# A change to a kernel

A Trainium2 kernel in raw Bass. Each change is traced through the code before it is run; then its result is given, and at the end why.

## The inputs

From the reference program:

~~~python
kernel_name = 'mk_gps_d1_gnn_r32_1caf4e'
~~~

The reference program's inputs, by name, type and shape:

~~~text
x: float32 [3125, 256]
src: int32 [50000]
dst: int32 [50000]
edge_attr_128: float32 [50000, 128]
L0_gnn_W_edge: float32 [128, 256]
L0_gnn_b_edge: float32 [256]
L0_gnn_W1: float32 [256, 256]
L0_gnn_b1: float32 [256]
L0_gnn_W2: float32 [256, 256]
L0_gnn_b2: float32 [256]
L0_gnn_eps: float32 []
L0_gnn_gamma: float32 [256]
L0_gnn_beta: float32 [256]
L0_mix_Wq: float32 [256, 256]
L0_mix_Wkv: float32 [512, 256]
L0_mix_Wproj: float32 [256, 256]
L0_mix_bproj: float32 [256]
L0_ffn_Wr: float32 [256, 8]
L0_ffn_br: float32 [8]
L0_ffn_ln_g: float32 [8, 256]
L0_ffn_ln_b: float32 [8, 256]
L0_ffn_W1: float32 [8, 256, 1024]
L0_ffn_b1: float32 [8, 1024]
L0_ffn_W2: float32 [8, 1024, 256]
L0_ffn_b2: float32 [8, 256]
~~~

## The kernel

This version passes the check below. Parts that the changes do not touch are left out, as marked.

~~~python
import concourse.bass as bass
from concourse import mybir
from contextlib import ExitStack
F32 = mybir.dt.float32
F32R = mybir.dt.float32r
I32 = mybir.dt.int32
ALU = mybir.AluOpType
ACT = mybir.ActivationFunctionType
AX = mybir.AxisListType
PE = mybir.EngineType.PE
DVE = mybir.EngineType.DVE
ACT_ENGINE = mybir.EngineType.Activation
POOL = mybir.EngineType.Pool
P = 128
NODES, DIM = 3125, 256
EDGES, EDGE_DIM = 50000, 128
EXPERTS, HIDDEN = 8, 1024
HEAD_DIM = 32
HALVES = DIM // P
TILE = 125
TILES = NODES // TILE
CHUNK_TILES = 5
CHUNKS = TILES // CHUNK_TILES
GT = 6
GROUP = GT * P
GROUPS = -(-EDGES // GROUP)
TAIL = EDGES - (GROUPS - 1) * GROUP
PAIRS = GT // 2
# ... lines 29 to 35 stand in the diff
COL_CHUNKS = -(-NODES // COLS)
NODES_PAD = COLS * COL_CHUNKS
H_COLS = NODES_PAD + WINDOW
SLOTS = (2 * NODES + EXPERTS * (P - 1)) // P
LIST = P // 2
MAIN = SLOTS - 4
TOKS = 4
# ... lines 43 to 49 stand in the diff
LN_EPS = 1e-5
DMA_ROWS = 112
assert GROUPS % 2 == 0 and SLOTS <= LIST and MAIN % TOKS == 0 and CHUNKS % 2 == 1 and 2 * (TILES + COL_CHUNKS) + 2 == GROUPS
class Chain:
    def __init__(self, eng, sem, base=0):
        self.eng, self.sem, self.base, self.n = eng, sem, base, 0
# ... lines 56 to 59 left out
def build(nc, a, out):
    with ExitStack() as ctx:
        def sb(name, shape, dt=F32):
            return ctx.enter_context(nc.sbuf_tensor(name, shape, dt))
        def sem(name):
# ... lines 65 to 70 stand in the diff
        hT_offset = next_offset()
        hT = sb("hT", [P, HALVES, H_COLS])
        qT = sb("qT", [P, HALVES, NODES_PAD])
# ... lines 74 to 80 stand in the diff
                n *= d
            v = t[:, lo:lo + n]
            if len(dims) == 2:
                v = v.rearrange("p (a b) -> p a b", b=dims[1])
            if len(dims) == 3:
                v = v.rearrange("p (a b c) -> p a b c", b=dims[1], c=dims[2])
# ... lines 87 to 94 stand in the diff
        w_natural = view(work, 6144, 8, DIM)
        z1 = view(work, 0, 2, HALVES, COLS)
        y_cur = view(work, 0, 2, HALVES, CHUNK_TILES * TILE)
        xn_cur = view(work, 2560, 2, CHUNK_TILES, DIM)
        xnT = view(work, 5120, 4 * CHUNK_TILES, TILE).rearrange("p (u t h) c -> p u t h c", u=2, h=HALVES)
        ob = view(work, 6400, 2, 2 * CHUNK_TILES, P)
        oa = view(work, 0, 2, 2 * CHUNK_TILES, P)
        rt = view(work, 0, 6, TILES, EXPERTS)
        oh = work[:, 5120:5120 + 4 * CHUNK_TILES * LIST].rearrange("p (u s t c) -> p u s t c", u=2, s=2, t=CHUNK_TILES)
        tok = view(work, 0, TOKS, DIM)
# ... lines 105 to 112 stand in the diff
        hidT_hi = nc.alloc_sbuf_tensor_at("hidT_hi", [P, HIDDEN // P, P], F32R, offset=work_offset + 4 * 6144)
        hidT_lo = nc.alloc_sbuf_tensor_at("hidT_lo", [P, HIDDEN // P, P], F32R, offset=work_offset + 4 * 7168)
        early = wts[:, 5376:]
# ... lines 116 to 120 left out
        qn = view(early, 2304, HALVES, COLS)
        dinv = view(early, 3200, 2, HALVES, COLS)
        relT = sb("relT", [P, GROUPS, GT])
        srcT = sb("srcT", [P, GROUPS, GT], I32)
        idx_cur = sb("idx_cur", [P, GT], I32)
# ... lines 126 to 129 left out
        eaT = sb("eaT", [P, 2, GT, P])
# ... lines 131 to 189 left out
        x_in = [sem(f"x_in{c}") for c in range(CHUNKS)]
# ... lines 191 to 217 left out
        xg_in = [[sem(f"xg_in{u}_{q}") for q in range(PAIRS)] for u in range(NB)]
# ... lines 219 to 221 left out
        sums_done = sem("sums_done")
# ... lines 223 to 244 left out
        ao_ps = sem("ao_ps")
# ... lines 246 to 260 left out
        y_sum = sem("y_sum")
        y_T = sem("y_T")
        x1_ready = sem("x1_ready")
        x1_stats = sem("x1_stats")
        x1_stored = sem("x1_stored")
# ... lines 266 to 270 left out
        tk_ready = sem("tk_ready")
# ... lines 272 to 283 left out
        oa_ready = sem("oa_ready")
        list_step = sem("list_step")
# ... lines 286 to 297 stand in the diff
        tok_in = [sem(f"tok_in{i}") for i in range(TOKS)]
        tok_T = sem("tok_T")
# ... lines 300 to 307 left out
        y_ps = sem("y_ps")
# ... lines 309 to 316 left out
        def experts_of(engine, j, n):
            return nc.values_load_multi_w_load_instructions(ej_i[0:1, bass.ds(j + 3, n)], engines=(engine,), min_val=0,
                                                            max_val=EXPERTS - 1)[1]
# ... lines 320 to 322 left out
        def load_edges(sp, g, n, u, fresh):
            if not fresh:
                sp.wait_ge(eaT_ps, n - 1)
            rows = a["edge_attr_128"][bass.ds(g * GROUP, GROUP), :].rearrange("(p j) d -> p (j d)", j=GT)
            sp.dma_start(ea[:, u].rearrange("p j d -> p (j d)"), rows).then_inc(ea_in[u], 16)
        def load_tail(sp, n, u, passes):
# ... lines 329 to 334 left out
            rows = a["edge_attr_128"][start:start + full * GT, :].rearrange("(p j) d -> p (j d)", j=GT)
            sp.dma_start(ea[0:full, u].rearrange("p j d -> p (j d)"), rows).then_inc(ea_in[u], 16)
        def transpose_edges(pe, n, r, u, fresh=False):
# ... lines 338 to 343 left out
        def embed_edges(pe, n, u, fresh=False):
            pe.wait_ge(eaT_ready, n + 1)
            for q in range(PAIRS):
                if not fresh:
                    pe.wait_ge(sums_done, PAIRS * (n - 1) + q + 1)
# ... lines 349 to 353 left out
        def aggregate(pe, n, u, fresh=False):
# ... lines 355 to 358 left out
            for j in range(GT):
                if j % 2 == 0:
                    pe.wait_ge(msg_ready, PAIRS * n + j // 2 + 1)
# ... lines 362 to 365 left out
        def copy_edges(act, n, u, fresh, alone=0):
            act.wait_ge(eaT_ps, n + 1)
            if not fresh:
                act.wait_ge(e_ready, PAIRS * (n - 1 + alone))
            nc.scalar.copy(eaT[:, u].rearrange("p (b k) c -> p b (k c)", b=2), eaT_out).then_inc(eaT_ready, 1)
        def relu_messages(act, n, u):
            for q in range(PAIRS):
                act.wait_ge(sums_done, PAIRS * n + q + 1)
                nc.scalar.activation(msg[:, u, 2 * q:2 * q + 2], msg[:, u, 2 * q:2 * q + 2], ACT.Relu
                                     ).then_inc(msg_ready, 1)
        def mark_window(dve, g, u):
            nc.vector.tensor_tensor(onehot[:, u], iota_f[:].unsqueeze(1).to_broadcast([P, GT, P]),
                                    relT[:, bass.ds(g, 1)].rearrange("p a j -> p (a j)").unsqueeze(2).to_broadcast([P, GT, P]),
                                    ALU.is_equal).then_inc(onehot_ready, 1)
        def add_nodes(dve, n, r, b, u):
            for q in range(PAIRS):
                dve.wait_ge(e_ready, PAIRS * n + q + 1)
                dve.wait_ge(xg_in[b][q], 32 * (r + 1))
                nc.vector.tensor_tensor(msg[:, u, 2 * q:2 * q + 2],
                                        bank[2 + q][:].rearrange("p (k c) -> p k c", k=2),
                                        xg[b][:, 2 * q:2 * q + 2], ALU.add).then_inc(sums_done, 1)
        def add_window(dve, n, start, mixed, fresh=False):
# ... lines 388 to 391 left out
            w = hT[:, :, bass.ds(start, WINDOW)]
            nc.vector.tensor_tensor(w, bank[5][:, 0:HALVES * P].rearrange("p (h c) -> p h c", h=HALVES),
                                    w, ALU.add).then_inc(agg_read, 1)
        def mixed_by(n):
# ... lines 396 to 414 stand in the diff
                for d, s in node_rows(a["x"], xs[:, c * CHUNK_TILES:(c + 1) * CHUNK_TILES], c):
                    sp.dma_start(s, d).then_inc(x_in[c], 16)
# ... lines 417 to 423 left out
            for c in range(1, CHUNKS):
# ... lines 425 to 427 left out
            loads = [
                (eps1[:], a["L0_gnn_eps"].partition_broadcast(P)),
                (wr[:], a["L0_ffn_Wr"].rearrange("(k p) e -> p k e", p=P)),
                (br[:], a["L0_ffn_br"].partition_broadcast(P)),
            ]
            for n, name in enumerate(("L0_gnn_b1", "L0_gnn_b2", "L0_gnn_gamma", "L0_gnn_beta", "L0_mix_bproj")):
# ... lines 434 to 440 left out
                    sp.dma_start(s, d).then_inc(consts_in, 16)
            for c in range(CHUNKS):
# ... lines 443 to 458 stand in the diff
                with sp.Fori(0, WINDOWS) as w:
                    n0 = (w + 1) * GROUPS
                    with sp.Fori(0, GROUPS - 1) as g:
                        load_edges(sp, g, n0 + g + 1, 0, False)
                    load_tail(sp, n0 + GROUPS, 0, w + 1)
# ... lines 464 to 469 stand in the diff
                sp.wait_ge(x1_ready, 3 * c + 3)
                for d, s in node_rows(acc_table, xs[:, bass.ds(c * CHUNK_TILES, CHUNK_TILES)], c):
                    sp.dma_start(d, s).then_inc(x1_stored, 16)
                sp.wait_ge(tk_ready, c + 1)
                for d, s in node_rows(token_table, xn_cur[:, u], c):
# ... lines 475 to 496 stand in the diff
                sp.wait_ge(acc_in, 16 * SLOTS)
            with sp.Else():
                sp.nop()
# ... lines 500 to 504 left out
        def _(pool):
# ... lines 506 to 517 left out
            for b in range(P // HEAD_DIM):
                s = slice(b * HEAD_DIM, (b + 1) * HEAD_DIM)
# ... lines 520 to 533 left out
            for c in range(2):
                pool.wait_ge(rows_stored[c], 32 * ((CHUNKS + 1 - c) // 2))
            pool.wait_ge(tables_ready, 3)
            for n in range(GROUPS):
                rows = P if n < GROUPS - 1 else TAIL_ROWS
                if n >= NB:
                    pool.wait_ge(sums_done, PAIRS * (n - NB + 1))
                for j in range(GT):
                    pool.indirect_dma_start(out=xg[n % NB][0:rows, j], out_offset=None, in_=node_table,
                                            in_offset=bass.IndirectOffsetOnAxis(ap=srcT[0:rows, n, j:j + 1], axis=0)
                                            ).then_inc(xg_in[n % NB][j // 2], 16)
            again = pool.value_load(miss_i[0:1, 0:1], min_val=0, max_val=1)
            with pool.If(again > 0):
                with pool.Fori(0, WINDOWS) as w:
                    with pool.Fori(0, GROUPS) as g:
                        m = w * GROUPS + g
                        pool.wait_ge(sums_done, PAIRS * (m + GROUPS))
                        for q in range(PAIRS):
                            pool.wait_ge(xg_in[0][q], 32 * (m + rounds_of(0)))
                        nc.gpsimd.tensor_copy(idx_cur[:], srcT[:, bass.ds(g, 1)].rearrange("p a j -> p (a j)")
                                              ).then_inc(idx_ready, 1)
                        pool.wait_ge(idx_ready, m + 1)
                        pool.sem_inc(pool_passed, 1)
                        for j in range(GT):
                            pool.indirect_dma_start(out=xg[0][:, j], out_offset=None, in_=node_table,
                                                    in_offset=bass.IndirectOffsetOnAxis(ap=idx_cur[:, j:j + 1], axis=0)
                                                    ).then_inc(xg_in[0][j // 2], 16)
            with pool.Else():
                pool.nop()
            def add_attention(c, u):
                pool.wait_ge(y_relu, 2 * c + 2)
                nc.gpsimd.tensor_tensor(y_cur[:, u], y_cur[:, u], qT[:, :, bass.ds(c * (CHUNK_TILES * TILE), CHUNK_TILES * TILE)],
# ... lines 566 to 582 stand in the diff
                ts_ = bass.ds(c * CHUNK_TILES, CHUNK_TILES)
                for s in range(2):
                    o = oa[0:TILE, u, s * CHUNK_TILES:(s + 1) * CHUNK_TILES]
                    pool.wait_ge(oh_made, 2 * c + s + 1)
                    for k, v in enumerate((tokid[0:TILE, ts_], rs[0:TILE, (4, 5)[s], ts_])):
# ... lines 588 to 590 left out
            for c in range(CHUNKS):
                weigh_slots(c, c % 2, c < 2)
            for u in range(2):
                pool.wait_ge(tk_stored[u], 32 * ((CHUNKS + 1 - u) // 2))
            pool.wait_ge(x1_stored, 32 * CHUNKS)
            pool.wait_ge(trash_stored, 16)
            pool.wait_ge(tok_ready, 1)
            def fetch(j, r, u, fresh):
                pool.wait_ge(tok_in[u], 16 * r)
                nc.gpsimd.tensor_copy(tokc[:, u:u + 1], tok_i[:, bass.ds(j, 1)]).then_inc(cur_ready, 1)
                pool.wait_ge(cur_ready, j + 1)
                if not fresh:
                    pool.wait_ge(tok_T, j - TOKS + 1)
                pool.sem_inc(pool_passed, 1)
                pool.indirect_dma_start(out=tok[:, u], out_offset=None, in_=token_table,
                                        in_offset=bass.IndirectOffsetOnAxis(ap=tokc[:, u:u + 1], axis=0)
                                        ).then_inc(tok_in[u], 16)
            def put(j, u, fresh=False):
                if not fresh:
                    pool.wait_ge(acc_in, 16 * j)
                nc.gpsimd.tensor_copy(rowc[:, u:u + 1], row_i[:, bass.ds(j, 1)]).then_inc(row_ready, 1)
                pool.wait_ge(row_ready, j + 1)
                pool.wait_ge(y_w, j + 1)
                pool.sem_inc(pool_passed, 1)
                pool.indirect_dma_start(out=acc_table, out_offset=bass.IndirectOffsetOnAxis(ap=rowc[:, u:u + 1], axis=0),
                                        in_=ys[:, u], in_offset=None, compute_op=ALU.add).then_inc(acc_in, 16)
# ... lines 617 to 652 stand in the diff
        @block.tensor
        def _(pe):
# ... lines 655 to 658 left out
            for j in range(GT):
                nc.tensor.transpose(bank[4][:, j * GROUPS:(j + 1) * GROUPS], rel[:, j:GROUP:GT], ident[0:GROUPS, 0:GROUPS])
            for j in range(GT):
                last = nc.tensor.transpose(bank[5][:, j * GROUPS:(j + 1) * GROUPS], src_f[:, j:GROUP:GT], ident[0:GROUPS, 0:GROUPS])
# ... lines 663 to 732 left out
            def attn_out(c):
                pe.wait_ge(qn_ready, c + 1)
                pe.wait_ge(den_out, 2 * min(c + 2, COL_CHUNKS))
                if c >= 1:
                    pe.wait_ge(ao_ready, 2 * c)
                for o in range(HALVES):
# ... lines 739 to 741 left out
                    last.then_inc(ao_ps, 1)
# ... lines 743 to 809 left out
            def y_transpose(c, u, fresh):
                pe.wait_ge(y_sum, c + 1)
# ... lines 812 to 818 left out
            def row_transpose(c, u, fresh):
                pe.wait_ge(tk_ready, c + 1)
# ... lines 821 to 862 left out
            for c in range(CHUNKS):
# ... lines 864 to 870 left out
                    last = nc.tensor.transpose(bank[0][:, k * P:(k + 1) * P], tok[:, u, k * P:(k + 1) * P], ident[:])
                last.then_inc(tok_T, 1)
# ... lines 873 to 880 stand in the diff
                        pe.wait_ge(hid_b, 2 * (j - 1) + c + 1)
                    w_set = wsplit[:, bass.ds(par, 1)].rearrange("p a c -> p (a c)")
                    for k in range(HALVES):
                        for m, (x, lo) in enumerate(((xeT_hi, 0), (xeT_hi, W_COLS), (xeT_lo, 0))):
                            w = w_set[:, lo + k * HIDDEN + c * 512:lo + k * HIDDEN + (c + 1) * 512]
# ... lines 886 to 897 left out
            def slot_down(j, e, fresh):
# ... lines 899 to 901 left out
                w_set = wsplit[:, bass.ds(par, 1)].rearrange("p a c -> p (a c)")
# ... lines 903 to 909 left out
                last.then_inc(y_ps, 1)
            def slot_step(j, u, tok_u, r, e_here, e_next, fresh=False):
                slot_hidden_transpose(j, u, fresh)
                slot_up(j + 1, 1 - u, e_next, False)
                slot_transpose(j + 2, tok_u, r, False)
                slot_down(j, e_here, fresh)
# ... lines 916 to 943 left out
        def _(act):
# ... lines 945 to 952 left out
            act.dma_start(b_edge[:], a["L0_gnn_b_edge"].partition_broadcast(P)).then_inc(b_edge_in, 16)
# ... lines 954 to 965 left out
            nc.scalar.copy(wqT[:], bank[0][:].rearrange("p (k c) -> p k c", k=2)).then_inc(wT_copied, 1)
            for k in range(2):
                nc.scalar.copy(wkvT[:, k], bank[1 + k][:]).then_inc(wT_copied, 1)
            nc.scalar.copy(wpT[:], bank[3][:].rearrange("p (k c) -> p k c", k=2)).then_inc(wT_copied, 1)
            act.wait_ge(xn_ready, TILES)
            nc.scalar.preload_act_table(ACT.Exp)
            def mix_xT(t):
                if t >= 2:
                    act.wait_ge(mx_q, t - 1)
                nc.scalar.copy(xT_t[:, t % 2, :, 0:TILE], xT_out).then_inc(mx_xT, 1)
# ... lines 976 to 994 left out
            def copy_attn_w():
                act.wait_ge(aw_ps, 1)
                nc.scalar.copy(attn_w[:], bank[7][:].rearrange("p (h c) -> p h c", h=2)).then_inc(aw_ready, 1)
            def attn_den(c):
# ... lines 999 to 1001 left out
                for h in range(HALVES):
                    nc.scalar.activation(dinv[:, c % 2, h], bank[6 + h][:, 0:COLS],
                                         ACT.Identity, bias=tiny[:]).then_inc(den_out, 1)
            def attn_bias(c):
                for o in range(HALVES):
                    act.wait_ge(ao_ps, 2 * c + o + 1)
                    nc.scalar.activation(qT[:, o, c * COLS:(c + 1) * COLS], bank[6 + o][:, 0:COLS], ACT.Identity,
                                         bias=cvec[:, BPROJ, o:o + 1]).then_inc(ao_ready, 1)
# ... lines 1010 to 1014 left out
            for n in range(GROUPS):
# ... lines 1016 to 1025 left out
                    copy_attn_w()
                if n > DEN0 and (n - DEN0 - 1) % 2 == 0 and (n - DEN0 - 1) // 2 < COL_CHUNKS:
                    attn_den((n - DEN0 - 1) // 2)
# ... lines 1029 to 1034 stand in the diff
                with act.Fori(0, WINDOWS) as w:
                    with act.Fori(0, GROUPS) as g:
                        n = (w + 1) * GROUPS + g
                        copy_edges(act, n, 0, False, 1)
                        relu_messages(act, n, 0)
            with act.Else():
                act.nop()
            def mlp1(c, u, fresh):
                for o in range(HALVES):
# ... lines 1044 to 1046 left out
                    nc.scalar.activation(z1[:, u, o], bank[o][:, 0:COLS], ACT.Relu, bias=cvec[:, B1, o:o + 1]
                                         ).then_inc(z1_ready, 1)
            def mlp2(c, u):
                for o in range(HALVES):
                    act.wait_ge(z2_ps, 2 * c + o + 1)
                    nc.scalar.activation(hT[:, o, bass.ds(c * COLS, COLS)], bank[2 + o][:, 0:COLS], ACT.Identity,
                                         bias=cvec[:, B2, o:o + 1]).then_inc(z2_ready, 1)
# ... lines 1054 to 1067 left out
            def y_activate(c, u, fresh):
                if not fresh:
                    act.wait_ge(y_T, c - 1)
                for o in range(HALVES):
                    nc.scalar.activation(y_cur[:, u, o], hT[:, o, bass.ds(c * (CHUNK_TILES * TILE), CHUNK_TILES * TILE)],
                                         ACT.Relu, bias=bns[:, 3, o:o + 1], scale=bns[:, 2, o:o + 1]).then_inc(y_relu, 1)
            def normalise(c, r, u, fresh):
# ... lines 1075 to 1081 left out
                for k in range(CHUNK_TILES):
                    t = c * CHUNK_TILES + k
                    last = nc.scalar.activation(xn_cur[0:TILE, u, k], xs[0:TILE, bass.ds(t, 1)].rearrange("p a d -> p (a d)"),
                                                ACT.Identity, bias=ln[0:TILE, 5, bass.ds(t, 1)],
                                                scale=ln[0:TILE, 4, bass.ds(t, 1)])
                last.then_inc(tk_ready, 1)
            def copy_rows(c, u, fresh):
# ... lines 1089 to 1092 left out
                for b, m in enumerate((4, 4, 2)):
                    nc.scalar.copy(flat[:, 4 * b:4 * b + m], bank[4 + b][:, 0:m * TILE].rearrange("p (m c) -> p m c", m=m)
# ... lines 1095 to 1097 left out
            for c in range(CHUNKS):
                if c + 2 < CHUNKS:
# ... lines 1100 to 1102 left out
                    copy_rows(c - 1, (c - 1) % 2, c < 3)
            copy_rows(CHUNKS - 1, (CHUNKS - 1) % 2, False)
# ... lines 1105 to 1121 stand in the diff
                    s = hid[:, u, c * 512:(c + 1) * 512]
                    act.wait_ge(hid_b, 2 * j + c + 1)
                    nc.scalar.activation(s, s, ACT.Gelu).then_inc(hid_g, 1)
            def slot_copy(j, fresh):
                for c in range(2):
                    act.wait_ge(hidT_ps, 2 * j + c + 1)
                    if not fresh:
                        act.wait_ge(y_ps, j)
                    nc.scalar.copy(hidT_hi[:, 4 * c:4 * c + 4], bank[3 + c][:].rearrange("p (k c) -> p k c", k=4)
                                   ).then_inc(hidT_high, 1)
            def slot_high(j, u, fresh):
                act.wait_ge(xeT_half, 2 * j + 2)
                if not fresh:
                    act.wait_ge(hid_ps, 2 * (j - 1))
                nc.scalar.copy(xeT_hi[:, u], xeT[:, u]).then_inc(xe_hi, 1)
# ... lines 1137 to 1151 stand in the diff
            def slots(j0, n):
                fresh = j0 == 0
# ... lines 1154 to 1181 stand in the diff
            with act.If(second > 0):
                slots(MAIN, SLOTS - MAIN)
            with act.Else():
                act.nop()
        @block.vector
        def _(dve):
            step = Chain(dve, dve_chain)
            def moments_to_ln(chain, t, n):
                s = st[0:TILE, bass.ds(t, n)].rearrange("p t s -> p s t")
                L = ln[0:TILE, :, bass.ds(t, n)]
                chain(nc.vector.tensor_tensor(L[:, 0], s[:, 1], s[:, 4], ALU.subtract))
# ... lines 1193 to 1200 left out
            def norm_of_x(c):
                dve.wait_ge(x_in[c], 32)
                ts_ = slice(c * CHUNK_TILES, (c + 1) * CHUNK_TILES)
# ... lines 1204 to 1207 left out
                dve.sem_inc(var_ready, 1)
# ... lines 1209 to 1242 left out
            dve.wait_ge(rows_ready, CHUNKS - 1)
# ... lines 1244 to 1281 left out
            def attn_norm(c):
                dve.wait_ge(den_inv, PIECES * (c + 1))
                if c >= 1:
                    dve.wait_ge(ao_ps, 2 * c)
# ... lines 1286 to 1288 left out
            def windows_from(g):
                return nc.values_load_multi_w_load_instructions(base_row[0:1, g:g + GT], engines=(DVE,), min_val=0,
                                                                max_val=NODES - 1)[1]
            dve.wait_ge(h_zero, 1)
            h_group(0)
            for n in range(GROUPS):
# ... lines 1295 to 1300 stand in the diff
                    else:
                        mix_q(n // 2 - 1)
# ... lines 1303 to 1305 left out
                if 0 <= c < COL_CHUNKS:
                    attn_inverse(c, 2 * late)
                add_nodes(dve, n, n // NB, n % NB, n % 2)
                if 0 <= c < COL_CHUNKS:
# ... lines 1310 to 1312 left out
                if n >= 1:
                    if (n - 1) % GT == 0:
                        starts = windows_from(n - 1)
                    add_window(dve, n - 1, starts[(n - 1) % GT], mixed_by(n + 1), n == 1)
            add_window(dve, GROUPS - 1, starts[(GROUPS - 1) % GT], TILES)
            again = dve.value_load(miss_i[0:1, 0:1], min_val=0, max_val=1)
            with dve.If(again > 0):
# ... lines 1320 to 1324 left out
                nc.vector.tensor_scalar(rel, rel, float(4 * FAR), None, ALU.subtract).then_inc(pass_tables, 1)
# ... lines 1326 to 1329 left out
                with dve.Fori(0, WINDOWS) as w:
                    dve.wait_ge(pass_done, w + 1)
                    dve.sem_inc(pass_begun, 1)
# ... lines 1333 to 1337 left out
                    nc.vector.tensor_scalar(relT[:], relT[:], float(WINDOW), None, ALU.subtract).then_inc(pass_done, 1)
# ... lines 1339 to 1357 left out
            nc.vector.tensor_tensor(bns[:, 3], cvec[:, BETA], bns[:, 0], ALU.subtract).then_inc(bn_ready, 1)
            dve.wait_ge(x_again, 32 * CHUNKS)
            def residual(c):
                dve.wait_ge(y_T, c + 1)
                for b, m in enumerate((2, 2, 1)):
                    rows = xs[0:TILE, bass.ds(c * CHUNK_TILES + 2 * b, m)]
# ... lines 1364 to 1370 left out
                last.then_inc(x1_stats, 1)
                dve.wait_ge(x1_stats, c + 1)
# ... lines 1373 to 1405 left out
            dve.wait_ge(tk_scaled, CHUNKS)
# ... lines 1407 to 1421 left out
            nc.vector.tensor_tensor(S[:, 2], S[:, 1], S[:, 0], ALU.subtract).then_inc(gate_in, 1)
# ... lines 1423 to 1476 left out
            dve.wait_ge(list_step, CHUNKS)
# ... lines 1478 to 1483 left out
            def slot_scale(j, u, e, fresh):
# ... lines 1485 to 1487 left out
                for k in range(HALVES):
                    g = ln_g[:, bass.ds(e, 1), k]
                    b = ln_b[:, bass.ds(e, 1), k]
                    nc.vector.tensor_scalar(xeT[:, u, k], bank[0][:, k * P:(k + 1) * P], g, b, ALU.mult, ALU.add
                                            ).then_inc(xeT_half, 1)
            def slot_bias(j, u, e, fresh):
                for c in range(2):
# ... lines 1495 to 1497 left out
                    b1 = bias[:, bass.ds(e % 2, 1), c * 512:(c + 1) * 512].rearrange("p a c -> p (a c)")
                    nc.vector.tensor_tensor(hid[:, u, c * 512:(c + 1) * 512], bank[1 + c][:], b1, ALU.add).then_inc(hid_b, 1)
            def slot_copy(j, fresh):
                for c in range(2):
                    dve.wait_ge(hidT_high, 2 * j + c + 1)
                    if not fresh:
                        dve.wait_ge(y_ps, j)
                    nc.vector.tensor_tensor(hidT_lo[:, 4 * c:4 * c + 4], bank[3 + c][:].rearrange("p (k c) -> p k c", k=4),
                                            hidT_hi[:, 4 * c:4 * c + 4].bitcast(F32), ALU.subtract).then_inc(hidT_low, 1)
            def slot_low(j, u, fresh):
                dve.wait_ge(xe_hi, j + 1)
# ... lines 1509 to 1527 stand in the diff
                    dve.wait_ge(row_ready, j)
                b2 = bias[:, bass.ds(e % 2, 1), HIDDEN:HIDDEN + DIM].rearrange("p a c -> p (a c)")
# ... lines 1530 to 1536 stand in the diff
                slot_out(j, u, e[1], fresh)
            def slots(j0, n):
                fresh = j0 == 0
                e = [None, *experts_of(DVE, j0, 3)] if fresh else experts_of(DVE, j0 - 1, 4)
                slot_scale(j0, 0, e[1], fresh)
                slot_low(j0, 0, fresh)
                slot_bias(j0, 0, e[1], fresh)
                slot_scale(j0 + 1, 1, e[2], fresh)
                slot_low(j0 + 1, 1, fresh)
                slot_step(j0, 0, e, fresh)
                if n > 4:
                    with dve.Fori(0, (n - 4) // 4) as i:
                        e = experts_of(DVE, j0 + 4 * i, 7)
                        for k in range(4):
                            slot_step(j0 + 4 * i + 1 + k, (k + 1) % 2, e[k:k + 4])
                j = j0 + n - 3
# ... lines 1553 to 1563 stand in the diff
            with dve.If(second > 0):
                slots(MAIN, SLOTS - MAIN)
            with dve.Else():
                dve.nop()
_INS = ['x', 'src', 'dst', 'edge_attr_128', 'L0_gnn_W_edge', 'L0_gnn_b_edge', 'L0_gnn_W1', 'L0_gnn_b1', 'L0_gnn_W2',
        'L0_gnn_b2', 'L0_gnn_eps', 'L0_gnn_gamma', 'L0_gnn_beta', 'L0_mix_Wq', 'L0_mix_Wkv', 'L0_mix_Wproj',
        'L0_mix_bproj', 'L0_ffn_Wr', 'L0_ffn_br', 'L0_ffn_ln_g', 'L0_ffn_ln_b', 'L0_ffn_W1', 'L0_ffn_b1', 'L0_ffn_W2',
        'L0_ffn_b2']
def kernel(**inputs):
# ... lines 1573 to 1578 left out
    for name in _INS:
        a = _np.ascontiguousarray(inputs[name])
        arrays[f"in_{name}"] = a
        args[name] = nc.dram_tensor(f"in_{name}", a.shape, _mybir.dt.from_np(a.dtype), kind="ExternalInput").ap()
    out = nc.dram_tensor("out_0", (NODES, DIM), F32, kind="ExternalOutput").ap()
# ... lines 1584 to 1586 left out
~~~

## The check

Each version is built for the chip and then run in the instruction-level simulator with its race detector on. The run must end, and the outputs must be finite and agree with the reference within bounds. A version can fail by a data race, a semaphore race, a deadlock, NaN or inf, wrong values, a read of memory that it has not written, or a refusal by the build. The simulator fills memory that was never written with NaN and refuses most reads of bytes that still belong to an earlier tile. The race detector takes semaphore waits and drains, with what follows from them, as order. Queue order serves between TensorE's matmuls and transposes, except in the row-tile case below; on another engine it does not order a compute instruction's write after an earlier compute instruction's read, whatever the distance. It also counts as data races, when nothing orders them, two engines on one PSUM bank and 32-partition quadrant, reads included; two matmuls from different row tiles of one tiling mode into one bank and quadrant; and two Pool instructions in which different Q7 cores both read or both write the same 16 partitions, the cores being counted from each operand's start partition. A wait on an engine's compute instruction covers its earlier compute instructions. Most reads of SBUF or PSUM bytes last written under another tensor's name are refused, padding included.

## Change 1, to the kernel above

~~~diff
--- before.py
+++ after.py
@@ -29,7 +29,7 @@
 PIECES = 4
 TAIL_ROWS = -(-TAIL // GT)
 DEN0 = 2 * TILES + 1
-NB = 4
+NB = 2
 WINDOW = P
 WINDOWS = -(-NODES // WINDOW)
 COLS = 448
@@ -43,7 +43,7 @@
 W_COLS = HALVES * HIDDEN + HIDDEN // P * DIM
 W_PIECE = 1024
 W_PIECES = W_COLS // W_PIECE
-W_HALF = W_PIECES // 2
+SPLITS = EXPERTS * W_PIECES
 CONST_DMAS = 18
 L2_STEPS = 10
 FAR = 8192
@@ -65,6 +65,7 @@
             return ctx.enter_context(nc.semaphore(name))
         node_table = nc.dram_tensor("node_table", [NODES, DIM], F32).ap()
         token_table = nc.dram_tensor("token_table", [NODES, DIM], F32).ap()
+        split_table = nc.dram_tensor("split_table", [EXPERTS, P, 2 * W_COLS], F32).ap()
         acc_table = nc.dram_tensor("acc_table", [NODES + P, DIM], F32).ap()
         def next_offset():
             return -(-nc.sbuf_base // 32) * 32
@@ -74,7 +75,10 @@
         xs = sb("xs", [P, TILES, DIM])
         work_offset = next_offset()
         work = sb("work", [P, 9216])
+        wts_offset = next_offset()
         wts = sb("wts", [P, 10752])
+        stage_offset = next_offset()
+        stage = sb("stage", [P, W_PIECE])
         def view(t, lo, *dims):
             n = 1
             for d in dims:
@@ -87,8 +91,7 @@
             return v
         ea = view(work, 0, 2, GT, EDGE_DIM)
         xg_work = view(work, 1536, 2, GT, DIM)
-        xg_wts = view(wts, 0, 2, GT, DIM)
-        xg = [xg_work[:, 0], xg_work[:, 1], xg_wts[:, 0], xg_wts[:, 1]]
+        xg = [xg_work[:, 0], xg_work[:, 1]]
         msg = view(work, 4608, 2, GT, DIM)
         onehot = view(work, 7680, 2, GT, P)
         table_stage = view(work, 1536, 2, CHUNK_TILES, DIM)
@@ -105,8 +108,12 @@
         xeT = view(work, 1024, 2, HALVES, P)
         hid = view(work, 1536, 2, HIDDEN)
         ys = view(work, 4608, 2, DIM)
-        raw = wts[:, 0:W_COLS]
-        bias = view(wts, W_COLS, 2, HIDDEN + DIM)
+        raw = [wts[:, u * W_PIECE:(u + 1) * W_PIECE] for u in range(2)]
+        raw_hi = [nc.alloc_sbuf_tensor_at(f"raw_hi{u}", [P, W_PIECE], F32R, offset=wts_offset + 4 * (2 + u) * W_PIECE)
+                  for u in range(2)]
+        raw_lo = [nc.alloc_sbuf_tensor_at(f"raw_lo{u}", [P, W_PIECE], F32R, offset=o)
+                  for u, o in enumerate((wts_offset + 4 * 4 * W_PIECE, stage_offset))]
+        bias = view(wts, 5376, 2, HIDDEN + DIM)
         wsplit = nc.alloc_sbuf_tensor_at("wsplit", [P, 2, 2 * W_COLS], F32R, offset=hT_offset)
         xeT_hi = nc.alloc_sbuf_tensor_at("xeT_hi", [P, 2, HALVES, P], F32R, offset=work_offset + 4 * 5120)
         xeT_lo = nc.alloc_sbuf_tensor_at("xeT_lo", [P, 2, HALVES, P], F32R, offset=work_offset + 4 * 5632)
@@ -286,12 +293,12 @@
         list_zero = sem("list_zero")
         tok_ready = sem("tok_ready")
         lists_ready = sem("lists_ready")
-        raw_in = sem("raw_in")
-        bias_in = sem("bias_in")
-        raw_ready = sem("raw_ready")
-        whi_ready = sem("whi_ready")
-        wlo_ready = sem("wlo_ready")
-        wpool_ready = sem("wpool_ready")
+        raw_in = [sem(f"raw_in{u}") for u in range(2)]
+        raw_high = sem("raw_high")
+        raw_low = sem("raw_low")
+        split_stored = [sem(f"split_stored{u}") for u in range(2)]
+        w_in = [sem(f"w_in{u}") for u in range(2)]
+        bias_in = [sem(f"bias_in{u}") for u in range(2)]
         xe_hi = sem("xe_hi")
         w_ready = sem("w_ready")
         cur_ready = sem("cur_ready")
@@ -396,19 +403,39 @@
             return min(TILES, n // 2 + 1)
         def rounds_of(b):
             return len(range(b, GROUPS, NB))
+        def raw_piece(i):
+            e, q = i // W_PIECES, i % W_PIECES
+            if q < HALVES:
+                return a["L0_ffn_W1"][e][q * P:(q + 1) * P, :], raw[i % 2]
+            rows = W_PIECE // DIM * P
+            return (a["L0_ffn_W2"][e][(q - HALVES) * rows:(q - HALVES + 1) * rows, :].rearrange("(c p) d -> p c d", p=P),
+                    raw[i % 2].rearrange("p (c d) -> p c d", d=DIM))
+        def load_raw(sp, i):
+            if i >= 2:
+                sp.wait_ge(raw_low, i - 1)
+            d, s = raw_piece(i)
+            sp.dma_start(s, d).then_inc(raw_in[i % 2], 16)
+        def store_split(sp, i):
+            e, lo = i // W_PIECES, i % W_PIECES * W_PIECE
+            sp.wait_ge(raw_low, i + 1)
+            sp.dma_start(split_table[e, :, lo:lo + W_PIECE], raw_hi[i % 2][:].bitcast(F32)).then_inc(split_stored[i % 2], 16)
+            sp.dma_start(split_table[e, :, W_COLS + lo:W_COLS + lo + W_PIECE], raw_lo[i % 2][:].bitcast(F32)).then_inc(split_stored[i % 2], 16)
+        def round_high(act, i):
+            act.wait_ge(raw_in[i % 2], 16 * (i // 2 + 1))
+            if i >= 2:
+                act.wait_ge(split_stored[i % 2], 32 * (i // 2))
+            nc.scalar.copy(raw_hi[i % 2][:], raw[i % 2]).then_inc(raw_high, 1)
+        def round_low(dve, i):
+            dve.wait_ge(raw_high, i + 1)
+            if i >= 2:
+                dve.wait_ge(split_stored[i % 2], 32 * (i // 2))
+            nc.vector.tensor_tensor(raw_lo[i % 2][:], raw[i % 2], raw_hi[i % 2][:].bitcast(F32), ALU.subtract
+                                    ).then_inc(raw_low, 1)
         def load_weights(sp, e):
-            sp.dma_start(view(raw, 0, HALVES, HIDDEN), a["L0_ffn_W1"][e].rearrange("(k p) h -> p k h", p=P)
-                         ).then_inc(raw_in, 16)
-            sp.dma_start(view(raw, 2048, HIDDEN // P, DIM), a["L0_ffn_W2"][e].rearrange("(c p) d -> p c d", p=P)
-                         ).then_inc(raw_in, 16)
+            sp.dma_start(wsplit[:, e % 2].bitcast(F32), split_table[e]).then_inc(w_in[e % 2], 16)
         def load_biases(sp, e):
-            sp.dma_start(bias[:, e % 2, 0:HIDDEN], a["L0_ffn_b1"][e].partition_broadcast(P)).then_inc(bias_in, 16)
-            sp.dma_start(bias[:, e % 2, HIDDEN:HIDDEN + DIM], a["L0_ffn_b2"][e].partition_broadcast(P)).then_inc(bias_in, 16)
-        def piece(q):
-            return slice(q * W_PIECE, (q + 1) * W_PIECE)
-        def split_piece(e, q, low):
-            lo = (W_COLS if low else 0) + piece(q).start
-            return wsplit[:, bass.ds(e % 2, 1), lo:lo + W_PIECE].rearrange("p a c -> p (a c)")
+            sp.dma_start(bias[:, e % 2, 0:HIDDEN], a["L0_ffn_b1"][e].partition_broadcast(P)).then_inc(bias_in[e % 2], 16)
+            sp.dma_start(bias[:, e % 2, HIDDEN:HIDDEN + DIM], a["L0_ffn_b2"][e].partition_broadcast(P)).then_inc(bias_in[e % 2], 16)
         @block.sync
         def _(sp):
             def load_x(c):
@@ -443,16 +470,20 @@
                 sp.wait_ge(rows_ready, c + 1)
                 for d, s in node_rows(node_table, table_stage[:, c % 2], c):
                     sp.dma_start(d, s).then_inc(rows_stored[c % 2], 16)
-            load_biases(sp, 0)
+            load_raw(sp, 0)
             for n in range(2, GROUPS - 1):
                 load_edges(sp, n, n, n % 2, False)
+                if n % 2 == 1 and (n - 1) // 2 < SPLITS:
+                    load_raw(sp, (n - 1) // 2)
+                if n % 2 == 0 and n >= 6:
+                    store_split(sp, (n - 6) // 2)
                 c = n - 2 * TILES - 1
                 if 0 <= c < CHUNKS:
                     for d, s in node_rows(a["x"], xs[:, c * CHUNK_TILES:(c + 1) * CHUNK_TILES], c):
                         sp.dma_start(s, d).then_inc(x_again, 16)
             load_tail(sp, GROUPS - 1, 1, 0)
-            sp.wait_ge(sums_done, PAIRS * (GROUPS - 2))
-            load_weights(sp, 0)
+            for i in range((GROUPS - 2 - 6) // 2 + 1, SPLITS):
+                store_split(sp, i)
             sp.wait_ge(tables_ready, 3)
             again = sp.value_load(miss_i[0:1, 0:1], min_val=0, max_val=1)
             with sp.If(again > 0):
@@ -464,6 +495,8 @@
             with sp.Else():
                 sp.nop()
             sp.wait_ge(edges_done, 2)
+            load_biases(sp, 0)
+            sp.wait_ge(ao_ps, 2 * COL_CHUNKS)
             load_biases(sp, 1)
             sp.dma_start(acc_table[NODES:NODES + P, :], ek[:]).then_inc(trash_stored, 16)
             def store_rows(c, u):
@@ -475,22 +508,29 @@
                     sp.dma_start(d, s).then_inc(tk_stored[u], 16)
             for c in range(CHUNKS):
                 store_rows(c, c % 2)
+            for u in range(2):
+                sp.wait_ge(split_stored[u], 16 * SPLITS)
+            sp.wait_ge(y_sum, CHUNKS)
+            def weights_there(e):
+                sp.wait_ge(bias_in[e % 2], 32 * (e // 2 + 1))
+                sp.wait_ge(w_in[e % 2], 16 * (e // 2 + 1))
+                sp.sem_inc(w_ready, 1)
             for e in range(EXPERTS):
-                if e >= 1:
-                    sp.wait_ge(wlo_ready, W_HALF * e)
-                    sp.wait_ge(wpool_ready, W_HALF * e)
-                    load_weights(sp, e)
-                sp.wait_ge(raw_in, 32 * (e + 1))
-                sp.sem_inc(raw_ready, 1)
+                if e == 1:
+                    sp.wait_ge(x1_stats, CHUNKS)
+                    sp.wait_ge(tk_ready, CHUNKS)
+                    sp.wait_ge(x1_stored, 32 * CHUNKS)
                 if e == 2:
                     sp.wait_ge(lists_ready, 1)
                 if e >= 2:
                     done = sp.value_load(first_i[0:1, e - 1:e], min_val=1, max_val=SLOTS)
                     sp.wait_ge(y_b, done)
                     load_biases(sp, e)
-                sp.wait_ge(bias_in, 32 * max(e + 1, 2))
-                sp.sem_inc(w_ready, 1)
-            sp.sem_inc(raw_ready, 1)
+                load_weights(sp, e)
+                if e == 1:
+                    weights_there(0)
+                if e >= 1:
+                    weights_there(e)
             sp.wait_ge(acc_in, 16 * MAIN)
             second = sp.value_load(more_i[0:1, 0:1], min_val=0, max_val=1)
             with sp.If(second > 0):
@@ -566,17 +606,6 @@
                                         ALU.add).then_inc(y_sum, 1)
             for c in range(CHUNKS):
                 add_attention(c, c % 2)
-            def split_weights(e):
-                for q in range(W_HALF, W_PIECES):
-                    pool.wait_ge(whi_ready, W_PIECES * e + q + 1)
-                    nc.gpsimd.tensor_tensor(split_piece(e, q, True), raw[:, piece(q)], split_piece(e, q, False).bitcast(F32),
-                                            ALU.subtract).then_inc(wpool_ready, 1)
-            pool.wait_ge(y_sum, CHUNKS)
-            for q in range(W_HALF):
-                pool.wait_ge(whi_ready, q + 1)
-                nc.gpsimd.tensor_tensor(split_piece(0, q, True), raw[:, piece(q)], split_piece(0, q, False).bitcast(F32),
-                                        ALU.subtract).then_inc(wlo_ready, 1)
-            split_weights(0)
             def weigh_slots(c, u, fresh):
                 if not fresh:
                     pool.wait_ge(list_step, c - 1)
@@ -617,36 +646,20 @@
             for k in range(TOKS):
                 fetch(k, 0, k, True)
             pool.wait_ge(lists_ready, 1)
-            def split_where_new(e_last, e_here):
-                with pool.If(e_here > e_last):
-                    split_weights(e_here + 1)
-                with pool.Else():
-                    pool.nop()
-            e = experts_of(POOL, 0, TOKS)
             for k in range(TOKS):
                 fetch(TOKS + k, 1, k, False)
-                if k == 0:
-                    split_weights(e[0] + 1)
-                else:
-                    split_where_new(e[k - 1], e[k])
                 put(k, k % 2, k == 0)
             with pool.Fori(1, MAIN // TOKS - 1) as i:
-                e = experts_of(POOL, TOKS * i - 1, TOKS + 1)
                 for k in range(TOKS):
                     fetch(TOKS * (i + 1) + k, i + 1, k, False)
-                    split_where_new(e[k], e[k + 1])
                     put(TOKS * i + k, k % 2)
-            e = experts_of(POOL, MAIN - TOKS - 1, TOKS + 1)
             for k in range(TOKS):
-                split_where_new(e[k], e[k + 1])
                 put(MAIN - TOKS + k, k % 2)
             second = pool.value_load(more_i[0:1, 0:1], min_val=0, max_val=1)
             with pool.If(second > 0):
-                e = experts_of(POOL, MAIN - 1, TOKS + 1)
                 for k in range(TOKS):
                     fetch(MAIN + k, MAIN // TOKS, k, False)
                 for k in range(TOKS):
-                    split_where_new(e[k], e[k + 1])
                     put(MAIN + k, k % 2)
             with pool.Else():
                 pool.nop()
@@ -873,8 +886,6 @@
             def slot_up(j, u, e, fresh):
                 pe.wait_ge(xeT_low, j + 1)
                 pe.wait_ge(w_ready, e + 1)
-                pe.wait_ge(wlo_ready, W_HALF * e + W_HALF)
-                pe.wait_ge(wpool_ready, W_HALF * e + W_HALF)
                 par = e % 2
                 for c in range(2):
                     if not fresh:
@@ -1029,6 +1040,8 @@
                 if n >= DEN0 + 4 and (n - DEN0 - 4) % 2 == 0:
                     attn_bias((n - DEN0 - 4) // 2)
                 relu_messages(act, n, n % 2)
+                if n % 2 == 0 and n >= 2:
+                    round_high(act, (n - 2) // 2)
             attn_bias(COL_CHUNKS - 1)
             again = act.value_load(miss_i[0:1, 0:1], min_val=0, max_val=1)
             with act.If(again > 0):
@@ -1105,17 +1118,7 @@
             act.wait_ge(gate_in, 1)
             nc.scalar.activation(rs[0:TILE, 3], rs[0:TILE, 2], ACT.Exp).then_inc(gate_exp, 1)
             nc.scalar.preload_act_table(ACT.Gelu)
-            def split_weights(e, j):
-                act.wait_ge(raw_ready, e + 1)
-                if j is not None:
-                    act.wait_ge(y_ps, j)
-                for q in range(W_PIECES):
-                    nc.scalar.copy(split_piece(e, q, False), raw[:, piece(q)]).then_inc(whi_ready, 1)
-            act.wait_ge(y_sum, CHUNKS)
             act.wait_ge(tk_ready, CHUNKS)
-            act.wait_ge(x1_stats, CHUNKS)
-            act.wait_ge(x1_stored, 32 * CHUNKS)
-            split_weights(0, None)
             act.wait_ge(lists_ready, 1)
             def slot_gelu(j, u):
                 for c in range(2):
@@ -1137,15 +1140,8 @@
             def slot_weigh(j, u, fresh):
                 act.wait_ge(y_b, j + 1)
                 nc.scalar.activation(ys[:, u], ys[:, u], ACT.Identity, scale=slot_f[:, 1, bass.ds(j, 1)]).then_inc(y_w, 1)
-            def slot_step(j, u, e_last, e_here, fresh=False):
+            def slot_step(j, u, fresh=False):
                 slot_copy(j, fresh)
-                if e_last is None:
-                    split_weights(e_here + 1, None)
-                else:
-                    with act.If(e_here > e_last):
-                        split_weights(e_here + 1, j)
-                    with act.Else():
-                        act.nop()
                 slot_gelu(j + 1, 1 - u)
                 slot_high(j + 2, u, False)
                 slot_weigh(j, u, fresh)
@@ -1154,28 +1150,17 @@
                 slot_high(j0, 0, fresh)
                 slot_gelu(j0, 0)
                 slot_high(j0 + 1, 1, fresh)
-                e = [None, *experts_of(ACT_ENGINE, j0, 1)] if fresh else experts_of(ACT_ENGINE, j0 - 1, 2)
-                slot_step(j0, 0, e[0], e[1], fresh)
+                slot_step(j0, 0, fresh)
                 if n > 4:
                     with act.Fori(0, (n - 4) // 4) as i:
-                        e = experts_of(ACT_ENGINE, j0 + 4 * i, 5)
                         for k in range(4):
-                            slot_step(j0 + 4 * i + 1 + k, (k + 1) % 2, e[k], e[k + 1])
+                            slot_step(j0 + 4 * i + 1 + k, (k + 1) % 2)
                 j = j0 + n - 3
-                e = experts_of(ACT_ENGINE, j - 1, 4)
-                slot_step(j, 1, e[0], e[1])
+                slot_step(j, 1)
                 slot_copy(j + 1, False)
-                with act.If(e[2] > e[1]):
-                    split_weights(e[2] + 1, j + 1)
-                with act.Else():
-                    act.nop()
                 slot_gelu(j + 2, 1)
                 slot_weigh(j + 1, 0, False)
                 slot_copy(j + 2, False)
-                with act.If(e[3] > e[2]):
-                    split_weights(e[3] + 1, j + 2)
-                with act.Else():
-                    act.nop()
                 slot_weigh(j + 2, 1, False)
             slots(0, MAIN)
             second = act.value_load(more_i[0:1, 0:1], min_val=0, max_val=1)
@@ -1295,6 +1280,8 @@
                 if n + 1 < GROUPS:
                     h_group(n + 1)
                 mark_window(dve, n, n % 2)
+                if n % 2 == 1 and n >= 3:
+                    round_low(dve, (n - 3) // 2)
                 if 1 <= n <= 2 * TILES:
                     if n % 2 == 1:
                         mix_k(n // 2)
@@ -1509,19 +1496,6 @@
                 if not fresh:
                     dve.wait_ge(hid_ps, 2 * (j - 1))
                 nc.vector.tensor_tensor(xeT_lo[:, u], xeT[:, u], xeT_hi[:, u].bitcast(F32), ALU.subtract).then_inc(xeT_low, 1)
-            def split_weights(e):
-                for q in range(W_HALF):
-                    dve.wait_ge(whi_ready, W_PIECES * e + q + 1)
-                    nc.vector.tensor_tensor(split_piece(e, q, True), raw[:, piece(q)], split_piece(e, q, False).bitcast(F32),
-                                            ALU.subtract).then_inc(wlo_ready, 1)
-            def split_where_new(e_last, e_here):
-                if e_last is None:
-                    split_weights(e_here + 1)
-                else:
-                    with dve.If(e_here > e_last):
-                        split_weights(e_here + 1)
-                    with dve.Else():
-                        dve.nop()
             def slot_out(j, u, e, fresh):
                 dve.wait_ge(y_ps, j + 1)
                 if not fresh:
@@ -1530,7 +1504,6 @@
                 nc.vector.tensor_tensor(ys[:, u], bank[5][:, 0:DIM], b2, ALU.add).then_inc(y_b, 1)
             def slot_step(j, u, e, fresh=False):
                 slot_copy(j, fresh)
-                split_where_new(e[0], e[1])
                 slot_bias(j + 1, 1 - u, e[2], False)
                 slot_scale(j + 2, u, e[3], False)
                 slot_low(j + 2, u, False)
@@ -1553,11 +1526,9 @@
                 e = experts_of(DVE, j - 1, 4)
                 slot_step(j, 1, e)
                 slot_copy(j + 1, False)
-                split_where_new(e[1], e[2])
                 slot_bias(j + 2, 1, e[3], False)
                 slot_out(j + 1, 0, e[2], False)
                 slot_copy(j + 2, False)
-                split_where_new(e[2], e[3])
                 slot_out(j + 2, 1, e[3], False)
             slots(0, MAIN)
             second = dve.value_load(more_i[0:1, 0:1], min_val=0, max_val=1)
~~~

### Trace

1. The diff by hunk.
- NB 4→2; W_HALF gives way to SPLITS = 8·4 = 32.
- New DRAM `split_table` [8, 128, 8192]; new 4 KiB tensor `stage`; `xg` keeps its two `work` buffers.
- `raw` becomes two pieces at wts 0..2047; `raw_hi` takes 2048..4095, `raw_lo0` 4096..5119, and `raw_lo1` is in `stage`; `bias` moves to 5376..7935.
- Semaphores: `raw_in`, `split_stored`, `w_in`, `bias_in` by parity, plus `raw_high`, `raw_low`.
- Helpers load, split and store pieces; SP calls them in the edge loop, ACT calls `round_high`, DVE `round_low`.
- SP loads ready-split weights into `wsplit`; splitting leaves Pool, ACT, DVE, and PE loses two waits.

2. Constants. GROUPS = 66, TAIL = 80, CHUNKS = 5, COL_CHUNKS = 7, DEN0 = 51, W_COLS = 4096, SLOTS = 56, MAIN = 52. The loop assert gives 2·32+2 = 66.

3. Is every piece loaded, rounded and stored once? `load_raw(0)` is before the loop; odd n = 3..63 give i = 1..31. `round_high` at even n = 2..64 gives 0..31. `round_low` at odd n = 3..65 gives 0..31. `store_split` at n = 6..64 gives 0..29, and `range((GROUPS - 2 - 6) // 2 + 1, SPLITS)` adds 30 and 31. Each parity gets 16 pieces × 2 DMAs × 16 = 512 = `16 * SPLITS`.

4. Can the piece pipeline deadlock? For i = 2, SP at n=5 waits `raw_low >= 1`, from DVE at n=3, which needs `raw_high >= 1` from ACT n=2. ACT at n=6 needs `raw_in[0] >= 32` (SP n=5) and `split_stored[0] >= 32` (SP n=6, behind `eaT_ps >= 5`). In the middle, i = 15: ACT n=32 needs SP n=31 and piece 13's store at SP n=32, which needs `raw_low >= 14` from DVE n=29. Last, i = 31: ACT n=64 needs piece 29's store at SP n=64, whose `raw_low >= 30` comes from DVE n=61. No cycle through these lines.

5. New coupling: DVE at odd n waits for ACT's whole iteration n-1. Could ACT n-1 need DVE n? Its `relu_messages(n-1)` needs `add_nodes(n-1)`, already issued. `attn_bias` runs at n = 55, 57, ...; at n=55 it needs chunk 0 normalised. The line that sets DVE's chunk is left out, as are parts of the mix code. With 14 steps for 7 chunks ending at 65, chunk 0 would fall at 52 and 53, in time. Nothing printed makes a cycle.

6. Races on the piece buffers. `load_raw(i)` overwrites raw[i%2] after `raw_low >= i-1`, so `round_low(i-2)` is done, and that waited for `round_high(i-2)`. `raw_hi` is rewritten after `split_stored >= 32*(i//2)`: i=2 needs 32, i=3 needs 32, i=4 needs 64, the full total of both DMAs of each pair. The Trainium skill warns that partial counts of two DMAs sharing a semaphore prove nothing; here only the full total is awaited and the next pair cannot start before it. `raw_lo` has the same wait.

7. Names. `raw` is written and read as `wts`; `raw_hi`/`raw_lo` are written by ACT/DVE and read by DMA under their own names; `wsplit` is written and read as `wsplit`. `raw_lo1` covers 1024 floats, exactly `stage`.

8. Who holds wts 0..1023 when `load_raw(0)` goes out? The old `xg_wts` user is gone and `early` begins at 5376. Views in the left-out lines cannot be checked.

9. Piece layout. q<2 takes W1 rows q·128.., columns q·1024.., as the old `(k p) h`. q = 2, 3 take 512 rows of W2 as four 256-wide blocks, the old columns 2048 and 3072. Low halves go to W_COLS + lo, which `slot_up` reads with `lo = W_COLS`.

10. xg with two buffers. Gather n waits `sums_done >= 3(n-1)`, so group n-2 has been added. DVE waits 32·(n//2+1). n=65 uses buffer 1, whose rows past 14 hold group 63. The second pass takes rounds_of(0) = 33, matching groups 0, 2, ..., 64.

11. Bias. bias[0] at early 0..1279 is written after `edges_done`, the place and wait that the old bias[1] had. bias[1] covers early 1280..2559 and meets `qn` at 2304. `ao_ps >= 14` says that every `attn_out` has finished reading `qn`. What fills 1280..2303 is not printed; both waits stand before the write.

12. `wsplit` against older bytes. hT is 2·3264 = 6528 floats, qT 6272, so xs starts at 12800. Set 0 covers 0..8191: hT and part of qT. `y_sum >= 5` follows Pool's qT reads and, through `y_relu`, ACT's hT reads. Set 1 covers 8192..16383: the rest of qT and 3584 floats of xs. SP waits `x1_stats`, `tk_ready` and `x1_stored >= 160` at e = 1, covering residual, normalise and store. Closed.

13. Reuse for e >= 2. `y_b >= first_i[e-1]` puts `slot_out` past expert e-2's last slot, hence PE's `slot_down` on that set and DVE's bias reads. The bias already used this wait. `weights_there` waits 16·(e//2+1) and 32·(e//2+1), one load per parity outstanding. `w_ready` reaches e+1 in order: 0 and 1 at e=1, then one each. An expert with no slot could stall `slot_up` before `slot_down`, but the old bias path had the same need.

14. Removed waits. Pool loses `y_sum` before `weigh_slots`, which writes `oa` over `y_cur`; `oh_made` from DVE lies behind `residual`, whose `y_T` lies behind `y_sum`. ACT loses `y_sum`, `x1_stats`, `x1_stored`; these guarded `wsplit`, now guarded on SP. Its first slot write, `xeT_hi`, waits `xeT_half`, behind DVE's `list_step` wait. PE's lost waits are replaced by `w_ready`, raised after `w_in`.

15. Legality. DMAs go F32 to F32 through `bitcast`, so there is no cast on SP; the skill reserves casts for GpSimd issue. Matmuls then read float32r bytes that a DMA brought; the values were rounded by ACT/DVE. Whether the builder objects to a DMA producer of float32r operands, the Trainium skill does not say. Space grows by 4 KiB; the total cannot be formed.

16. Weighing. No certain fault appears. The riskiest access is the load of `wsplit` set 1 over xs, closed by `sp.wait_ge(x1_stored, 32 * CHUNKS)` with its two neighbours; next come the unseen holders of early 1280..2303 and of wts 0..1023. The forecast is a pass.

Verdict before the run: it passes the check (chance of passing: 77 in 100).

### Result

The version passed the check. It also gave the right result on a Trainium2 chip.

## Why change 1 passed

A near version failed with a data race:

~~~text
RaceCondition: Single-core race (core 0)
WRITE(wts) without proper synchronization with prior op READ(wts) which is PE instruction #1909, but this WRITE is only synchronized with PE instructions through #1906. The current op is SDMA packets on HWDGE queue of SP (qSPDynamicHW) engines 0,1,2,3,4,5,6,7,8,9,10,11,12,13,14,15 (#212 on engine 0).
Prior Instruction I-5246 :  PE Matmult out=[dt.float32@banks_set+3584:[[4096, 128], [1, 448]]] in=[dt.float32@wts_set+7680:[[10752, 128], [1, 448]], dt.float32@attn_w_set+128:[[512, 128], [1, 128]]] start_tensor_calc=True stop_tensor_calc=False tile_size=(128, 128) tile_position=(0, 0) 
[cut]
~~~

From that version to this one (the hunks that bear on the fault; 4 others are left out):

~~~diff
--- before.py
+++ after.py
@@ -497,4 +497,5 @@
             sp.wait_ge(edges_done, 2)
             load_biases(sp, 0)
+            sp.wait_ge(ao_ps, 2 * COL_CHUNKS)
             load_biases(sp, 1)
             sp.dma_start(acc_table[NODES:NODES + P, :], ek[:]).then_inc(trash_stored, 16)
~~~

`bias` moved from `view(wts, W_COLS, 2, HIDDEN + DIM)` to `view(wts, 5376, 2, HIDDEN + DIM)`. `bias[1]` now covers wts 6656..7935. `qn` is `view(early, 2304, HALVES, COLS)`, wts 7680..8575, so the 256 b2 columns of `bias[1]` lie on the start of `qn`. In the kernel before the change `bias[1]` ended at 6655, below `qn`.

The line that keeps the load right is `sp.wait_ge(ao_ps, 2 * COL_CHUNKS)`: 14 increments, two per `attn_out` over seven chunks, each on the last matmul of a half, and a wait on an engine's compute instruction covers its earlier compute instructions (the check's rule).

The near version had only `edges_done` there. Its message names PE #1909 reading 448 columns from `wts_set+7680` into `banks_set+3584`, which is bank 7, `bank[6 + o]` with o = 1. The write, on the SP queue, was ordered only through PE #1906. It is likely the b2 DMA of `load_biases(sp, 1)`, whose 7680..7935 falls inside the read's 7680..8127; the message prints no address for it. The new wait is what orders that DMA after the reads. The near version on a chip: not run.

The trace in hindsight. The forecast was right. Step 11 decided it: it found `bias[1]` meeting `qn` at early 2304 and closed it with `ao_ps >= 14`, the pair that the near version's message points to. Step 16 ranked the `wsplit` load over `xs` as riskiest, while the near version broke at the overlap of step 11. The pass settles for the checker the doubts about early 1280..2303, wts 0..1023, and DMA-written float32r operands; the chip run also gave the right result. Steps 5, 8 and 11 rested partly on left-out lines; step 13's remark on an expert without a slot was a guess.

To carry over. When a change moves a view inside a shared buffer, recompute its range against every other view of that buffer, and check that the wait before its first DMA write covers the last reader of the bytes newly overlapped.
